# A change to a kernel

A Trainium2 kernel in raw Bass. Each change is traced through the code before it is run; then its result is given, and at the end why.

## The inputs

The reference program's inputs, by name, type and shape:

~~~text
x: float32 [6250, 256]
src: int32 [100000]
dst: int32 [100000]
edge_attr_64: float32 [100000, 64]
L0_gnn_We: float32 [64, 256]
L0_gnn_be: float32 [256]
L0_gnn_W1: float32 [256, 256]
L0_gnn_b1: float32 [256]
L0_gnn_W2: float32 [256, 256]
L0_gnn_b2: float32 [256]
L0_gnn_gamma: float32 [256]
L0_gnn_beta: float32 [256]
L0_mix_ln1_w: float32 [256]
L0_mix_ln1_b: float32 [256]
L0_mix_Wx: float32 [256, 256]
L0_mix_bx: float32 [256]
L0_mix_Wq: float32 [32, 32]
L0_mix_Wk: float32 [32, 32]
L0_mix_Wv: float32 [32, 32]
L0_mix_Wo: float32 [256, 256]
L0_mix_bo: float32 [256]
L0_mix_ln2_w: float32 [256]
L0_mix_ln2_b: float32 [256]
L0_mix_W1: float32 [1024, 256]
L0_mix_b1: float32 [1024]
L0_mix_W2: float32 [256, 1024]
L0_mix_b2: float32 [256]
L0_ffn_W_gat: float32 [256, 16]
L0_ffn_att_src: float32 [4, 4]
L0_ffn_att_dst: float32 [4, 4]
L0_ffn_b_gat: float32 [16]
L0_ffn_ln_gamma: float32 [16]
L0_ffn_ln_beta: float32 [16]
L0_ffn_W1: float32 [4, 256, 512]
L0_ffn_b1: float32 [4, 512]
L0_ffn_W2: float32 [4, 512, 256]
L0_ffn_b2: float32 [4, 256]
L0_ffn_edge_index: int32 [2, 131072]
~~~

## The kernel

This version passes the check below. Parts that the changes do not touch are left out, as marked.

~~~python
from contextlib import ExitStack
import concourse.bass as bass
from concourse import mybir
F32 = mybir.dt.float32
BF16 = mybir.dt.bfloat16
I32 = mybir.dt.int32
ALU = mybir.AluOpType
ACT = mybir.ActivationFunctionType
AX = mybir.AxisListType
P = 128
N = 6250
D = 256
KD = D // P
# ... lines 14 to 18 left out
HB = B // 2
# ... lines 20 to 37 left out
HID = 4 * D
# ... lines 39 to 48 left out
    def done(self, ins):
        ins.then_inc(self.sem, 1)
        self.n += 1
# ... lines 52 to 63 left out
def build(nc, A, out):
    with ExitStack() as ctx:
        def dram(name, shape, dt=F32):
            return nc.dram_tensor(name, shape, dt).ap()
        def sb(name, shape, dt=F32):
            return ctx.enter_context(nc.sbuf_tensor(name, shape, dt))
# ... lines 70 to 92 left out
        with ExitStack() as first:
            def early(name, shape, dt=F32):
                return first.enter_context(nc.sbuf_tensor(name, shape, dt))
            M["zT"] = early("zT_all", [P, KD, AGR])
# ... lines 97 to 102 left out
            M["lo"] = early("lo", [P, S1 * CB])
# ... lines 104 to 115 left out
def norm_and_indices(nc, A, M):
    ident, eps, xn, stat = M["ident"], M["eps"], M["xn"], M["stat"]
    with ExitStack() as ctx:
        def sb(name, shape, dt=F32):
            return ctx.enter_context(nc.sbuf_tensor(name, shape, dt))
# ... lines 121 to 149 left out
        with nc.Block() as block:
# ... lines 151 to 163 left out
            def _(act):
# ... lines 165 to 169 left out
                def evict(n, T):
                    for k in range(KD):
                        act.wait_ge(s_zt[k], n + 1)
                        nc.scalar.activation(M["zT"][:, k, n * G * P:(n * G + T) * P], ps_z[n % 2 * KD + k][:, 0:T * P], ACT.Copy).then_inc(s_zc[k], 1)
# ... lines 174 to 205 left out
            def _(dve):
# ... lines 207 to 223 left out
                nc.vector.memset(M["zT"][:, :, NP:], 0.0)
# ... lines 225 to 258 left out
def gine_windows(nc, A, M):
    NHI = NBIN // P
    with ExitStack() as ctx:
        def sb(name, shape, dt=F32):
            return ctx.enter_context(nc.sbuf_tensor(name, shape, dt))
        sem = semaphores(nc, ctx)
        ps_e = [ctx.enter_context(nc.psum_tensor(f"ps_e{h}", [W1E, HB * D], F32)) for h in range(2)]
        ps_a = ctx.enter_context(nc.psum_tensor("ps_a", [P, 2, 512], F32))
# ... lines 267 to 309 left out
        with nc.Block() as block:
# ... lines 311 to 334 left out
            def _(pe):
                pe.wait_ge(s_pre, 2)
                pe.matmul(ps_a[:, 0, 0:S1], first[:, :], M["dst1"][:, :].rearrange("e (s b) -> e s b", b=B)[:, :, 0], start=True, stop=True).then_inc(s_base, 1)
                pe.matmul(ps_cnt[:, :], zerob[:, 0:P], zerob[:, 0:NHI], start=True, stop=False, skip_group_check=True)
                pe.matmul(ps_a[:, 1, 0:D], zerob[:, 0:P], zerob[:, :], start=True, stop=True).then_inc(s_am[1], 1)
# ... lines 340 to 348 left out
                def step(i, q, more):
# ... lines 350 to 356 left out
                    pe.matmul(ps_a[:, q, 0:D], zerob[:, 0:P], zerob[:, :], start=True, stop=False, skip_group_check=True)
                    for h in range(2):
# ... lines 359 to 361 left out
                        for b in range(h * HB, h * HB + HB):
                            for c in range(KD):
                                t = pe.matmul(ps_a[:, q, c * P:(c + 1) * P], msg[:, q, b, c * P:(c + 1) * P], inwin[:, q, b, :],
# ... lines 365 to 375 left out
            def _(act):
# ... lines 377 to 387 left out
                nc.scalar.activation(M["deg"][:, :], ps_cnt[:, :], ACT.Copy).then_inc(s_all, 1)
                act.wait_ge(s_clr, 32)
            @block.vector
            def _(dve):
# ... lines 392 to 399 left out
                c.done(nc.vector.tensor_copy(base[:, :], ps_a[:, 0, 0:S1]))
# ... lines 401 to 406 left out
                c.done(nc.vector.memset(M["lo"][:, :], -1.0))
# ... lines 408 to 417 left out
                c.done(nc.vector.scalar_tensor_tensor(M["lo"][:, 0:S2 * B], M["hi"][:, 0:S2 * B], -float(P), M["dst2"][:, :], ALU.mult, ALU.add))
# ... lines 419 to 432 left out
                def add_window(k, q):
                    at = nc.values_load(basei[0:1, k], engines=[dve.engine], min_val=0, max_val=N - 1,
                                        skip_runtime_bounds_check_because="VectorE clamped it to these bounds")
                    here = M["zT"][:, :, bass.ds(at, P)]
                    nc.vector.tensor_tensor(here, ps_a[:, q, 0:D].rearrange("p (c n) -> p c n", c=KD), here, ALU.add).then_inc(s_agg, 1)
                stage(0)
                stage(1)
                with dve.Fori(0, S1 // 2) as i:
                    for q in range(2):
# ... lines 442 to 449 left out
                        nc.vector.tensor_tensor(hot_lo[:, q, :, :], ps_io[:, None, :].broadcast_to([P, CB, P]),
                                                M["lo"][:, cols][:, :, None].broadcast_to([P, CB, P]), ALU.is_equal).then_inc(s_hot, 1)
# ... lines 452 to 464 left out
def gine_rest(nc, A, M):
    with ExitStack() as ctx:
        def sb(name, shape, dt=F32):
            return ctx.enter_context(nc.sbuf_tensor(name, shape, dt))
        sem = semaphores(nc, ctx)
        ps_e = [ctx.enter_context(nc.psum_tensor(f"ps_er{h}", [W1E, HB * D], F32)) for h in range(2)]
        ps_a = ctx.enter_context(nc.psum_tensor("ps_ar", [W1E, HB * D], F32))
        we = sb("we_r", [ED + 1, D])
        before = sb("before", [W1E, W1E])
# ... lines 474 to 505 left out
        with nc.Block() as block:
# ... lines 507 to 519 left out
            def _(pool):
# ... lines 521 to 532 left out
                def scatter(i, q):
                    pool.wait_ge(s_si, i * 2 + (q + 1))
                    for b in range(B):
# ... lines 536 to 539 left out
                        elif q == 1:
# ... lines 541 to 559 left out
            def _(pe):
                pe.wait_ge(s_w, 32)
                pe.wait_ge(s_ones, 1)
                with pe.Fori(0, S1 // 2) as i:
                    for q in range(2):
# ... lines 565 to 572 left out
                        for h in range(2):
                            pe.wait_ge(s_msg, k + (h + 1))
                            pe.wait_ge(s_agg, k + h)
                            for b in range(HB):
                                t = pe.matmul(ps_a[:, b * D:(b + 1) * D], same[:, q, h * HB + b, :], msg[:, h * HB + b, :], start=True, stop=True)
                            t.then_inc(s_am[q], 1)
            @block.scalar
            def _(act):
                with act.Fori(0, S1 // 2) as i:
                    for q in range(2):
# ... lines 583 to 586 left out
                        for h in range(2):
# ... lines 588 to 590 left out
                            nc.scalar.activation(agg[:, q, h * HB:(h + 1) * HB, :].rearrange("p b d -> p (b d)"), ps_a[:, :], ACT.Copy).then_inc(s_agg, 1)
# ... lines 592 to 666 left out
def add_table(nc, M):
    with ExitStack() as ctx:
# ... lines 669 to 674 left out
        with nc.Block() as block:
# ... lines 676 to 697 left out
            def _(dve):
                for n in range(NT):
                    dve.wait_ge(s_turn, n + 1)
                    here = M["zT"][:, :, n * P:(n + 1) * P]
# ... lines 702 to 707 left out
def mixer_context(nc, A, M):
    xn, stat, ident = M["xn"], M["stat"], M["ident"]
    HD = 32
    with ExitStack() as ctx:
        def sb(name, shape, dt=F32):
            return ctx.enter_context(nc.sbuf_tensor(name, shape, dt))
# ... lines 714 to 752 left out
        s_sub = [sem(f"s_sub{b}") for b in range(2)]
# ... lines 754 to 757 left out
        with nc.Block() as block:
# ... lines 759 to 785 left out
            def _(pe):
                pe.wait_ge(s_w, 64)
                pe.wait_ge(s_bd, 16 * 3 * P // HD)
                def turn(j, b, T):
                    i = j * 2 + b
                    pe.wait_ge(s_y, i + 1)
                    pe.wait_ge(s_yc, KD * i)
                    for t in range(T):
                        for k in range(KD):
                            m = pe.transpose(ps_y[:, k, t * P:(t + 1) * P], y[:, t, k * P:(k + 1) * P], ident[:, :])
                    m.then_inc(s_yt, 1)
# ... lines 797 to 811 left out
                over_groups_ahead(pe, [turn], first)
                pe.wait_ge(s_z, 1)
                pe.matmul(ps_c[:, :, :].rearrange("p c n -> p (c n)"), zer[:, 0:P], zer[:, :], start=True, stop=False, skip_group_check=True)
                def second(j, b, T):
# ... lines 816 to 826 left out
                    for t in range(T):
                        pe.wait_ge(s_sub[t % 2], i * 2 + t // 2)
# ... lines 829 to 837 left out
            def _(act):
                act.dma_start(M["zT_dram"], M["zT"][:, :, 0:NP]).then_inc(s_zst, 16)
# ... lines 840 to 854 left out
                def second(j, b, T):
                    i = j * 2 + b
                    for t in range(T):
                        act.wait_ge(s_sub[t % 2], i * 2 + (t // 2 + 1))
# ... lines 859 to 862 left out
            def _(dve):
# ... lines 864 to 892 left out
                def second(j, b, T):
                    i = j * 2 + b
                    for t in range(T):
                        dve.wait_ge(s_kv[t % 2], i * 2 + (t // 2 + 1))
                        dve.wait_ge(s_c, i * G)
                        nc.vector.tensor_tensor(ke[:, t, :, :], ps_kv[t % 2][:, :, 0:P], top[:, :, :], ALU.subtract).then_inc(s_sub[t % 2], 1)
# ... lines 899 to 905 left out
class Steps:
    def __init__(self, eng, sem, turn, per, base=0):
        self.eng, self.sem, self.turn, self.per, self.base, self.n = eng, sem, turn, per, base, 0
    def done(self, ins):
        ins.then_inc(self.sem, 1)
        self.n += 1
    def last(self):
        self.eng.wait_ge(self.sem, self.base + self.turn * self.per + self.n)
# ... lines 914 to 938 left out
        T, nT = G if i < NG else 1, G if n < NG else 1
        body(i // 2, i % 2, T, *[(lambda f=f: f(n // 2, n % 2, nT)) if n <= NG else (lambda: None) for f in ahead])
def over_groups_ahead(eng, ahead, body):
    def turn(j, b, T, nT):
        nj, nb = (j, 1) if b == 0 else (j + 1, 0)
        body(j, b, T, *[(lambda f=f: f(nj, nb, nT)) if nT else (lambda: None) for f in ahead])
    for f in ahead:
        f(0, 0, G)
    with eng.Fori(0, NG // 2 - 1) as j:
        for b in range(2):
            turn(j, b, G, G)
    turn(NG // 2 - 1, 0, G, G)
    turn(NG // 2 - 1, 1, G, 1)
    turn(NG // 2, 0, 1, 0)
def nodes_and_order(nc, A, M):
    xn, ident = M["xn"], M["ident"]
    HM = D // 32
    KH = HID // P
    NHI = NBIN // P
    C = E2 // P
    H = C // 2
    LC = 10
# ... lines 961 to 963 left out
    assert 1 << LC == C and 1 << LP == P
    assert FIRST + LP < NG
    with ExitStack() as ctx:
        def sb(name, shape, dt=F32):
            return ctx.enter_context(nc.sbuf_tensor(name, shape, dt))
# ... lines 969 to 973 left out
        mw2 = sb("mw2", [P, KH, D])
# ... lines 975 to 978 left out
        mb1 = sb("mb1", [P, KH])
# ... lines 980 to 983 left out
        zT = sb("zT", [P, KD, G * P])
        sT = sb("sT", [P, 2, KD, G * P])
        g1 = sb("g1", [P, KD, G * P])
# ... lines 987 to 994 left out
        hid = sb("hid", [P, KH, G * P])
# ... lines 996 to 1002 left out
        ps_a = ctx.enter_context(nc.psum_tensor("ps_a2", [P, KD, G * P], F32))
        ps_h = ctx.enter_context(nc.psum_tensor("ps_h", [P, G * P], F32))
        ps_t = ctx.enter_context(nc.psum_tensor("ps_kt", [P, H], F32))
        key = sb("key", [P, 2, C])
# ... lines 1007 to 1029 left out
        s_sub = sem("s_sub2")
        s_qe = sem("s_qe")
        s_q = sem("s_q")
        s_g1 = sem("s_g1")
        s_g1c = sem("s_g1c")
        s_qt = sem("s_qt")
        s_qtc = sem("s_qtc")
        s_go = sem("s_go")
# ... lines 1038 to 1043 left out
        s_or = sem("s_or")
# ... lines 1045 to 1049 left out
        s_m1 = sem("s_m1")
# ... lines 1051 to 1066 left out
        s_key = sem("s_key")
# ... lines 1068 to 1075 left out
        def ends_of_turn(n, back):
            u = LC * (LC + 1) // 2 % 2
            for r in range(1, n + 1):
                if r < n or back:
                    u = (1 - u + r) % 2
                if r < n:
                    u = (1 - u + LC) % 2
# ... lines 1083 to 1085 left out
        with nc.Block() as block:
            @block.sync
            def _(sp):
                for x in range(2):
                    sp.dma_start(key[:, x, :].bitcast(I32), A["ei"][x].rearrange("(p c) -> p c", p=P)).then_inc(s_ends[x], 16)
# ... lines 1091 to 1098 left out
                def move(j, b, T):
                    i = j * 2 + b
                    sp.wait_ge(s_st[b], 16 * j)
                    sp.dma_start(xm[:, b, :, 0:T * P], M["xm_dram"][:, :, bass.ds(i * (G * P), T * P)]).then_inc(s_xm[b], 16)
                    rows = T * P if T == G else LAST
                    sp.dma_start(sT[:, b, :, 0:T * P], M["zT_dram"][:, :, bass.ds(i * (G * P), T * P)]).then_inc(s_sT[b], 16)
                    if T == 1:
                        sp.wait_ge(s_clear, 1)
                    r = P if T == G else LAST
                    sp.wait_ge(s_gt[b], j)
                    sp.dma_start(xr[0:r, b, 0:T, :], A["x"][bass.ds(i * (G * P), rows), :].rearrange("(t p) d -> p t d", p=r)).then_inc(s_xr[b], 16)
                over_groups(sp, move)
                sp.wait_ge(s_list, 1)
                sp.dma_start(M["order"].rearrange("(p c) o -> p (c o)", p=P), key[:, 0, :].bitcast(I32)).then_inc(s_put, 16)
                sp.wait_ge(s_put, 16)
            @block.gpsimd
            def _(pool):
                nc.gpsimd.memset(lower[:, :], 1.0).then_inc(s_pool, 1)
                nc.gpsimd.iota(pidx[:, :], pattern=[[0, 1]], base=0, channel_multiplier=1).then_inc(s_const, 1)
                pool.wait_ge(s_pool, 1)
                nc.gpsimd.affine_select(out=lower[:, :], in_=lower[:, :], compare_op=ALU.is_gt, fill=0.0,
                                        base=0, pattern=[[1, P]], channel_multiplier=-1).then_inc(s_const, 1)
                pool.wait_ge(s_w, 16 * 17)
                def ahead(j, b, T):
                    if T == 1:
                        pool.wait_ge(s_gt[0], NG // 2)
                        nc.gpsimd.memset(xr[:, 0, 0, :], 0.0).then_inc(s_clear, 1)
                def group(j, b, T, after):
                    i = j * 2 + b
                    c = Steps(pool, s_poolg, i, 2 + G)
                    after()
                    pool.wait_ge(s_rs, i + 1)
                    pool.sem_inc(s_pass2, 1)
                    for t in range(T):
                        c.done(nc.gpsimd.tensor_scalar(hg[:, t, :], hg[:, t, :], mv[:, 0, t, 0:1], rs[:, 0, t:t + 1], ALU.subtract, ALU.mult))
                    c.last()
                    c.done(nc.gpsimd.tensor_tensor(hg[:, 0:T, :], hg[:, 0:T, :], gg[:, None, :].broadcast_to([P, T, D]), ALU.mult))
                    c.last()
                    c.done(nc.gpsimd.tensor_tensor(hg[:, 0:T, :], hg[:, 0:T, :], gb[:, None, :].broadcast_to([P, T, D]), ALU.add))
                    c.last()
                    pool.wait_ge(s_xr[b], j * 16 + 16)
                    nc.gpsimd.tensor_tensor(hg[:, 0:T, :], hg[:, 0:T, :], xr[:, b, 0:T, :], ALU.add).then_inc(s_gt[b], 1)
                    c.end(T == G)
                over_groups_ahead(pool, [ahead], group)
                pool.wait_ge(s_start, 1)
                nc.gpsimd.partition_all_reduce(M["most"][:, 1:2], M["most"][:, 0:1], P, bass.bass_isa.ReduceOp.max).then_inc(s_pool, 1)
            @block.tensor
            def _(pe):
                pe.wait_ge(s_const, 2)
                pe.wait_ge(s_set, 1)
                pe.matmul(ps_t[:, 0:NHI], lower[:, :], M["deg"][:, :], start=True, stop=True)
                pe.matmul(ps_t[:, NHI:2 * NHI], ones[:, :], M["deg"][:, :], start=True, stop=True).then_inc(s_off, 1)
                pe.wait_ge(s_w, 16 * 17)
                def turn_keys(i, back, h):
                    n = i - FIRST + (0 if back else 1)
                    if not 1 <= n <= LP:
                        return
                    pe.wait_ge((s_across if back else s_ready)[h], n)
                    m = turn_no(n, back, h)
                    pe.wait_ge(s_start, 1)
                    if m:
                        pe.wait_ge(s_copied, m)
                    u = ends_of_turn(n, back)[0]
                    for g in range(H // P):
                        t = pe.transpose(ps_t[:, g * P:(g + 1) * P], key[:, u, h * H + g * P:h * H + (g + 1) * P], ident[:, :])
                    t.then_inc(s_turned, 1)
                def turn(dst, src, T, s):
                    for t in range(T):
                        for k in range(KD):
                            m = pe.transpose(dst[:, k, t * P:(t + 1) * P], src[:, t, k * P:(k + 1) * P], ident[:, :])
                    m.then_inc(s, 1)
                def queries(j, b, T):
                    i = j * 2 + b
                    pe.wait_ge(s_xm[b], j * 16 + 16)
                    pe.wait_ge(s_ytc, i)
                    for t in range(T):
                        for k in range(KD):
                            o = t * D + k * P
                            m = pe.matmul(ps_a[:, o // (G * P), o % (G * P):o % (G * P) + P], xm[:, b, k, t * P:(t + 1) * P], M["wq"][:, :], start=True, stop=True)
                    m.then_inc(s_ql, 1)
# ... lines 1179 to 1193 stand in the diff
                        for k in range(KD):
                            m = pe.matmul(ps_n[:, t, :], zT[:, k, t * P:(t + 1) * P], mix[:, k, :], start=(k == 0), stop=(k == KD - 1))
                    m.then_inc(s_o, 1)
                def second(j, b, T):
                    i = j * 2 + b
                    pe.wait_ge(s_or, i + 1)
                    for t in range(T):
                        for k in range(KD):
                            m = pe.matmul(ps_n[:, t, :], g1[:, k, t * P:(t + 1) * P], gw2[:, k, :], start=(k == 0), stop=(k == KD - 1))
                    m.then_inc(s_go, 1)
                def group(j, b, T, queries_next, front_next, second_next):
                    i = j * 2 + b
                    w = T * P
                    turn_keys(i, 1, 0)
                    pe.wait_ge(s_y2, i + 1)
                    pe.wait_ge(s_x3c, i)
                    turn(ps_a, y2, T, s_yt)
                    pe.wait_ge(s_ytc, i + 1)
                    pe.wait_ge(s_g1c, i + 1)
                    for c in range(KH):
                        if c == 2:
                            turn_keys(i, 1, 1)
                        pe.wait_ge(s_ge, KH * i + max(c - 1, 0))
                        for k in range(KD):
                            m = pe.matmul(ps_m[c % 2][:, 0:w], mw1[:, k, c * P:(c + 1) * P], zT[:, k, 0:w], start=(k == 0), stop=(k == KD - 1))
                        m.then_inc(s_m1, 1)
                    queries_next()
                    pe.wait_ge(s_ge, KH * i + KH)
                    pe.wait_ge(s_gr, i + 1)
                    for t in range(T):
                        if t >= 2:
                            turn_keys(i, 0, t - 2)
                        for c in range(KH):
                            m = pe.matmul(ps_n[:, t, :], hid[:, c, t * P:(t + 1) * P], mw2[:, c, :], start=(c == 0), stop=(c == KH - 1))
                    m.then_inc(s_m2, 1)
                    front_next()
                    pe.wait_ge(s_x3, i + 1)
                    turn(ps_a, y2, T, s_x3t)
                    second_next()
                    pe.wait_ge(s_x3c, i + 1)
                    for t in range(T):
                        for k in range(KD):
                            m = pe.matmul(ps_h[:, t * HC:(t + 1) * HC], x3T[:, b, k, t * P:(t + 1) * P], wgat[:, k, :], start=(k == 0), stop=(k == KD - 1))
                    m.then_inc(s_h, 1)
                for k in range(KD):
                    m = pe.transpose(ps_h[:, k * P:(k + 1) * P], M["kv"][:, k, :], ident[:, :])
                m.then_inc(s_kvt, 1)
                pe.wait_ge(s_kvc, 1)
                for k in range(KD):
                    m = pe.matmul(ps_n[:, k, :], kvt[:, k, :], wo[:, k, :], start=True, stop=True)
                m.then_inc(s_mix, 1)
                pe.wait_ge(s_mixc, 1)
                over_groups_unrolled([queries, front, second], group)
            @block.scalar
            def _(act):
                def copy_keys(i, back, h):
                    n = i - FIRST + (0 if back else 1)
                    if not 1 <= n <= LP:
                        return
                    act.wait_ge(s_turned, turn_no(n, back, h) + 1)
                    u = ends_of_turn(n, back)[1]
                    nc.scalar.activation(key[:, u, h * H:(h + 1) * H], ps_t[:, :], ACT.Copy).then_inc(s_copied, 1)
                def queries(j, b, T):
                    act.wait_ge(s_sub, j * 2 + (b + 1))
                    nc.scalar.activation(q[:, 0:T, :], q[:, 0:T, :], ACT.Exp).then_inc(s_qe, 1)
# ... lines 1259 to 1274 stand in the diff
                    copy_keys(i, 1, 0)
                    act.wait_ge(s_yt, i + 1)
                    for k in range(KD):
                        m = nc.scalar.activation(zT[:, k, 0:w], ps_a[:, k, 0:w], ACT.Identity, bias=l2b[:, k:k + 1], scale=l2w[:, k:k + 1])
                    m.then_inc(s_ytc, 1)
                    for c in range(KH):
                        if c == 2:
                            copy_keys(i, 1, 1)
                        act.wait_ge(s_m1, KH * i + (c + 1))
                        nc.scalar.activation(hid[:, c, 0:w], ps_m[c % 2][:, 0:w], ACT.Gelu, bias=mb1[:, c:c + 1]).then_inc(s_ge, 1)
                    queries_next()
                    copy_keys(i, 0, 0)
                    copy_keys(i, 0, 1)
                    front_next()
                    act.wait_ge(s_x3t, i + 1)
                    act.wait_ge(s_st[b], 16 * j)
                    for k in range(KD):
                        m = nc.scalar.activation(x3T[:, b, k, 0:w], ps_a[:, k, 0:w], ACT.Copy)
                    m.then_inc(s_x3c, 1)
                    act.wait_ge(s_x3c, i + 1)
                    act.dma_start(M["x3T_dram"][:, :, bass.ds(i * (G * P), w)], x3T[:, b, :, 0:w]).then_inc(s_st[b], 16)
                act.wait_ge(s_w, 16 * 17)
                act.wait_ge(s_kvt, 1)
                nc.scalar.activation(kvt[:, :, :].rearrange("p k n -> p (k n)"), ps_h[:, 0:KD * P], ACT.Copy).then_inc(s_kvc, 1)
                act.wait_ge(s_mix, 1)
                nc.scalar.activation(mix[:, :, :], ps_n[:, 0:KD, :], ACT.Copy).then_inc(s_mixc, 1)
                over_groups_unrolled([queries, front], group)
                act.wait_ge(s_st[0], 16 * (NG // 2 + 1))
                act.wait_ge(s_st[1], 16 * (NG // 2))
                act.wait_ge(s_rows, 1)
                act.dma_start(M["row_dram"].rearrange("(t p) c -> p t c", p=P), M["rows"][:, :, :]).then_inc(s_row, 16)
                act.wait_ge(s_row, 16)
            @block.vector
            def _(dve):
                z = Chain(dve, s_set)
                k = Chain(dve, s_key)
                done = [0, 0]
                def half(u, h):
                    return key[:, u, h * H:(h + 1) * H]
                def sign(at, by):
                    return nc.vector.tensor_scalar(at, at, by, None, ALU.mult)
                def pairs(x, d):
                    x = x.rearrange("p (m t d) -> p m t d", t=2, d=d)
                    return x[:, :, 0, :], x[:, :, 1, :]
                def within(u, h, d, end=None):
                    a, b = pairs(half(u, h), d)
                    lo, up = pairs(half(1 - u, h), d)
                    dve.wait_ge(s_key, done[h])
                    k.done(nc.vector.tensor_tensor(lo, a, b, ALU.min))
                    last = nc.vector.tensor_tensor(up, a, b, ALU.max)
                    if end is not None:
                        last.then_inc(end, 1)
# ... lines 1327 to 1337 stand in the diff
                    z.last()
                    dve.wait_ge(s_off, 1)
                    z.done(nc.vector.tensor_copy(tot[:, 0, 1:NHI], ps_t[:, NHI:2 * NHI - 1]))
                    z.last()
                    w, u = 1, 0
                    while w < NHI:
                        z.done(nc.vector.tensor_copy(tot[:, 1 - u, 0:w], tot[:, u, 0:w]))
                        z.done(nc.vector.tensor_tensor(tot[:, 1 - u, w:NHI], tot[:, u, w:NHI], tot[:, u, 0:NHI - w], ALU.add))
                        z.last()
                        w, u = 2 * w, 1 - u
                    z.done(nc.vector.tensor_tensor(M["off"][:, :], ps_t[:, 0:NHI], tot[:, u, :], ALU.add))
                    z.done(nc.vector.tensor_reduce(M["most"][:, 0:1], M["deg"][:, 0:NT], AX.X, ALU.max))
                    z.last()
                    dve.sem_inc(s_start, 1)
                    z.done(nc.vector.tensor_scalar(reachf[:, :], M["off"][0:1, NT:NT + 1], float(SLOTS - 1), float(E2 - 1), ALU.add, ALU.min))
                    z.last()
                    z.done(nc.vector.tensor_scalar(M["reach"][:, :], reachf[:, :], float(R3 * P * MB), None, ALU.max))
                def keys():
                    dst, src = key[:, 1, :].bitcast(I32), key[:, 0, :].bitcast(I32)
                    dve.wait_ge(s_ends[1], 16)
                    dve.wait_ge(s_ends[0], 16)
                    z.done(nc.vector.tensor_scalar(dst, dst, float(KEYTOP), None, ALU.add))
                    z.done(nc.vector.tensor_scalar(src, src, float(N - 1), None, ALU.min))
                    dve.wait_ge(s_const, 2)
                    for i in range(LP):
                        z.done(nc.vector.tensor_single_scalar(bit[:, i:i + 1], pidx[:, :], LP - 1 - i, ALU.logical_shift_right))
                    z.last()
                    z.done(nc.vector.tensor_single_scalar(dst, dst, 13, ALU.logical_shift_left))
                    z.done(nc.vector.scalar_tensor_tensor(sgn[:, 1:LP], bit[:, 0:LP - 1], -2.0, bit[:, 1:LP], ALU.mult, ALU.add))
                    z.done(nc.vector.tensor_copy(sgn[:, 0:1], bit[:, 0:1]))
                    z.last()
                    z.done(nc.vector.tensor_tensor(src, dst, src, ALU.bitwise_or))
                    z.done(nc.vector.tensor_scalar(sgn[:, :], sgn[:, :], -2.0, 1.0, ALU.mult, ALU.add))
                    z.last()
                    top = LP - 1
                    z.done(nc.vector.tensor_copy(flip[:, 0:1], sgn[:, top:LP]))
                    z.done(nc.vector.tensor_scalar(flip[:, 1:2], sgn[:, top:LP], -1.0, None, ALU.mult))
                    for n in range(1, LP):
                        z.done(nc.vector.tensor_tensor(flip[:, 1 + n:2 + n], sgn[:, LP - n:LP - n + 1], sgn[:, top - n:LP - n], ALU.mult))
                    z.done(nc.vector.tensor_copy(flip[:, 1 + LP:2 + LP], sgn[:, 0:1]))
                    z.last()
# ... lines 1379 to 1405 stand in the diff
                            k.done(sign(half(u, h), flip[:, h:h + 1]))
                        else:
                            sign(half(u, h), flip[:, 2:3]).then_inc(s_ready[h], 1)
                        done[h] = k.n
                def across(n, h):
                    u = ends_of_turn(n, 0)[1]
                    dve.wait_ge(s_copied, turn_no(n, 0, h) + 1)
                    for j in reversed(range(n)):
                        within(u, h, 1 << j, s_across[h] if j == 0 else None)
                        u = 1 - u
                def along(n):
                    u = ends_of_turn(n, 1)[1]
                    dve.wait_ge(s_copied, turn_no(n, 1, 1) + 1)
# ... lines 1419 to 1426 stand in the diff
                            dve.wait_ge(s_key, done[h])
                            sign(half(u, h), flip[:, 2 + n:3 + n]).then_inc(s_ready[h], 1)
                    else:
                        dve.wait_ge(s_key, max(done))
                        nc.vector.tensor_tensor(key[:, 0, :].bitcast(I32), key[:, u, :].bitcast(I32), low13[:, 0:1].broadcast_to([P, C]), ALU.bitwise_and).then_inc(s_list, 1)
                def while_queries(i):
                    if i == 0:
                        level(4, 0, 4)
                        level(5, 0, 1)
                    elif i == 1:
                        level(6, 2, 6)
                        level(7, 0, 4)
                    elif i == 2:
                        level(8, 3, 8)
                        level(9, 0, 2)
                    elif i == 3:
                        level(10, 0, 6)
                    elif i == FIRST:
                        level(10, 6, 10)
                    elif 1 <= i - FIRST <= LP:
                        along(i - FIRST)
                def while_hidden(i):
                    if i == 0:
                        level(5, 1, 5)
                    elif i == 1:
                        level(7, 4, 7)
                    elif i == 2:
                        level(9, 2, 6)
                    elif 1 <= i - FIRST + 1 <= LP:
                        across(i - FIRST + 1, 0)
                def while_attention(i):
                    if i == 0:
                        level(6, 0, 2)
                    elif i == 1:
                        level(8, 0, 3)
                    elif i == 2:
                        level(9, 6, 9)
                    elif 1 <= i - FIRST + 1 <= LP:
                        across(i - FIRST + 1, 1)
                z.done(nc.vector.memset(ones[:, :], 1.0))
                offsets()
                keys()
                for n in range(1, 4):
                    level(n, 0, n)
                dve.wait_ge(s_w, 16 * 17)
                def softmax(j, b, T):
                    i = j * 2 + b
                    c = Steps(dve, s_dve, i, 3)
                    logits = ps_a[:, :, :].rearrange("p k (m s) -> p (k m) s", s=32)[:, 0:T * HM, :]
                    qh = q[:, 0:T, :].rearrange("p t (m s) -> p (t m) s", s=32)
                    n = T * HM
                    dve.wait_ge(s_ql, i + 1)
                    c.done(nc.vector.tensor_reduce(qm[:, 0:n], logits, AX.X, ALU.max))
                    c.last()
                    dve.wait_ge(s_qt, i)
                    nc.vector.tensor_tensor(qh, logits, qm[:, 0:n, None].broadcast_to([P, n, 32]), ALU.subtract).then_inc(s_sub, 1)
                    dve.wait_ge(s_qe, i + 1)
                    c.done(nc.vector.tensor_reduce(qs[:, 0:n], qh, AX.X, ALU.add))
                    c.last()
                    c.done(nc.vector.reciprocal(qs[:, 0:n], qs[:, 0:n]))
                    c.last()
                    nc.vector.tensor_tensor(qh, qh, qs[:, 0:n, None].broadcast_to([P, n, 32]), ALU.mult).then_inc(s_q, 1)
                    c.end(T == G)
                def moments(x, n, c, T):
                    for t in range(T):
                        c.done(nc.vector.bn_stats(bst[:, n, t, :], x[:, t, :]))
                    c.last()
                    dve.sem_inc(s_pass2, 1)
                    for t in range(T):
                        c.done(nc.vector.bn_aggr(mv[:, n, t, :], bst[:, n, t, :]))
                    c.last()
                def front(j, b, T):
                    i = j * 2 + b
                    here = bass.ds(i * G, T)
                    c = Steps(dve, s_dvef, i, 1 + 2 * G + RSQRT_STEPS)
                    dve.wait_ge(s_o, i + 1)
                    nc.vector.tensor_tensor(h[:, 0:T, :], ps_n[:, 0:T, :], bo[:, None, :].broadcast_to([P, T, D]), ALU.add).then_inc(s_or, 1)
                    dve.wait_ge(s_or, i + 1)
                    c.done(nc.vector.tensor_tensor(h[:, 0:T, :], h[:, 0:T, :], xn[:, here, :], ALU.add))
                    c.last()
# ... lines 1507 to 1562 left out
def gat_edges_and_experts(nc, A, M):
    R = R3
    KE = EH // P
    with ExitStack() as ctx:
        def sb(name, shape, dt=F32):
            return ctx.enter_context(nc.sbuf_tensor(name, shape, dt))
# ... lines 1569 to 1585 left out
        s_go = sem("s_go4")
# ... lines 1587 to 1593 left out
        with nc.Block() as block:
# ... lines 1595 to 1645 left out
            def _(pe):
                pe.wait_ge(s_w, 16 * (3 * NE + 1))
                def group(j, b, T):
                    i = j * 2 + b
                    w = T * P
                    def up(e):
# ... lines 1652 to 1665 left out
                    up(0)
                    for e in range(NE):
                        if e + 1 < NE:
                            up(e + 1)
# ... lines 1670 to 1672 left out
            def _(act):
                act.wait_ge(s_w, 16 * (3 * NE + 1))
                def group(j, b, T):
# ... lines 1676 to 1679 left out
                    for e in range(NE):
                        if e >= 2:
                            act.wait_ge(s_n[b], j * NE + (e - 1))
                        elif b == 1:
                            act.wait_ge(s_n[0], j * NE + (NE + e - 1))
                        elif T == G:
# ... lines 1686 to 1703 left out
def attend_and_combine(nc, A, M, out):
    K = SLOTS
    EB = NG // 2
    with ExitStack() as ctx:
        def sb(name, shape, dt=F32):
            return ctx.enter_context(nc.sbuf_tensor(name, shape, dt))
# ... lines 1710 to 1752 left out
        s_sub = sem("s_sub5")
# ... lines 1754 to 1759 left out
        s_go = sem("s_go5")
# ... lines 1761 to 1764 left out
        with nc.Block() as block:
# ... lines 1766 to 1774 left out
            def _(act):
                with act.Fori(0, rounds(act)) as turn:
                    def group(j, b, T):
                        act.wait_ge(s_sub, turn * (NG + 1) + (j * 2 + (b + 1)))
# ... lines 1779 to 1791 left out
            def _(pool):
                nc.gpsimd.iota(slot[:, :], pattern=[[1, K]], base=0, channel_multiplier=0).then_inc(s_iota, 1)
                with pool.Fori(0, rounds(pool)) as turn:
                    pool.wait_ge(s_round, turn + 1)
                    pool.sem_inc(s_go, 1)
                    def load(j, b, T):
                        i = turn * (NG + 1) + (j * 2 + b)
                        pool.wait_ge(s_read[b], turn * (NG // 2 + 1 - b) + j)
# ... lines 1800 to 1808 left out
            def _(dve):
# ... lines 1810 to 1827 left out
                with dve.Fori(0, rounds(dve)) as turn:
                    s = Steps(dve, s_dr, turn, 4)
# ... lines 1830 to 1832 left out
                    dve.wait_ge(s_round, turn + 1)
# ... lines 1834 to 1838 left out
                    def group(j, b, T):
                        n = j * 2 + b
                        i = turn * (NG + 1) + n
                        here = bass.ds(n * G, T)
                        full = 12 + G
                        s = Steps(dve, s_dl, n, full, base=turn * (NG * full + full + 1 - G))
                        row = el[:, b, 0:T, :].rearrange("p t (k c) -> p t k c", c=ROWC)
                        le = e[:, 0:T, 0:K, :]
                        dve.wait_ge(s_el[b], turn * (16 * (NG // 2 * G + 1 - b)) + j * (16 * G) + 16 * T)
# ... lines 1848 to 1858 left out
                        nc.vector.tensor_tensor(le, le, mn[:, 0:T, None, :].broadcast_to([P, T, K, HEADS]), ALU.subtract).then_inc(s_sub, 1)
# ... lines 1860 to 1873 left out
                        dve.wait_ge(s_read[b], turn * (NG // 2 + 1 - b) + (j + 1))
# ... lines 1875 to 1985 left out
~~~

## The check

Each version is built for the chip and then run in the instruction-level simulator with its race detector on. The run must end, and the outputs must be finite and agree with the reference within bounds. A version can fail by a data race, a semaphore race, a deadlock, NaN or inf, wrong values, a read of memory that it has not written, or a refusal by the build. The simulator fills memory that was never written with NaN and refuses most reads of bytes that still belong to an earlier tile.

## Change 1, to the kernel above

~~~diff
--- before.py
+++ after.py
@@ -1179,15 +1179,14 @@
                 def front(j, b, T):
                     i = j * 2 + b
                     w = T * P
+                    pe.wait_ge(s_q, i + 1)
+                    turn(ps_a, q, T, s_qt)
                     pe.wait_ge(s_sT[b], j * 16 + 16)
                     pe.wait_ge(s_ge, KH * i)
-                    pe.wait_ge(s_sub, i + 1)
                     for o in range(KD):
                         for k in range(KD):
                             m = pe.matmul(ps_m[o][:, 0:w], gw1[:, k, o * P:(o + 1) * P], sT[:, b, k, 0:w], start=(k == 0), stop=(k == KD - 1))
                     m.then_inc(s_g1, 1)
-                    pe.wait_ge(s_q, i + 1)
-                    turn(ps_a, q, T, s_qt)
                     pe.wait_ge(s_qtc, i + 1)
                     pe.wait_ge(s_mr, i)
                     for t in range(T):
@@ -1259,16 +1258,16 @@
                 def front(j, b, T):
                     i = j * 2 + b
                     w = T * P
+                    act.wait_ge(s_qt, i + 1)
+                    act.wait_ge(s_m1, KH * i)
+                    for k in range(KD):
+                        m = nc.scalar.activation(zT[:, k, 0:w], ps_a[:, k, 0:w], ACT.Copy)
+                    m.then_inc(s_qtc, 1)
                     act.wait_ge(s_g1, i + 1)
                     act.wait_ge(s_go, i)
                     for k in range(KD):
                         m = nc.scalar.activation(g1[:, k, 0:w], ps_m[k][:, 0:w], ACT.Relu, bias=gb1[:, k:k + 1])
                     m.then_inc(s_g1c, 1)
-                    act.wait_ge(s_qt, i + 1)
-                    act.wait_ge(s_m1, KH * i)
-                    for k in range(KD):
-                        m = nc.scalar.activation(zT[:, k, 0:w], ps_a[:, k, 0:w], ACT.Copy)
-                    m.then_inc(s_qtc, 1)
                 def group(j, b, T, queries_next, front_next):
                     i = j * 2 + b
                     w = T * P
@@ -1327,11 +1326,15 @@
                     else:
                         k.done(last)
                     done[h] = k.n
+                def whole(u, d):
+                    a, b = pairs(key[:, u, :], d)
+                    lo, up = pairs(key[:, 1 - u, :], d)
+                    dve.wait_ge(s_key, max(done))
+                    k.done(nc.vector.tensor_tensor(lo, a, b, ALU.min))
+                    k.done(nc.vector.tensor_tensor(up, a, b, ALU.max))
+                    done[0] = done[1] = k.n
                 def between(u):
-                    dve.wait_ge(s_key, max(done))
-                    k.done(nc.vector.tensor_tensor(half(1 - u, 0), half(u, 0), half(u, 1), ALU.min))
-                    k.done(nc.vector.tensor_tensor(half(1 - u, 1), half(u, 0), half(u, 1), ALU.max))
-                    done[0] = done[1] = k.n
+                    whole(u, H)
                 def offsets():
                     z.done(nc.vector.memset(low13[:, :], NBIN - 1))
                     z.done(nc.vector.memset(tot[:, :, :], 0.0))
@@ -1379,27 +1382,24 @@
                 def level(level, first, last):
                     u = level * (level - 1) // 2 % 2
                     if level == 1:
-                        for h in range(2):
-                            odd = half(0, h).rearrange("p (m t d) -> p m t d", t=2, d=2)[:, :, 1, :]
-                            k.done(sign(odd, -1.0))
-                            done[h] = k.n
+                        k.done(sign(key[:, 0, :].rearrange("p (m t d) -> p m t d", t=2, d=2)[:, :, 1, :], -1.0))
+                        done[0] = done[1] = k.n
                     for j in reversed(range(level)):
                         if first <= level - 1 - j < last:
-                            if 1 << j == H:
-                                between(u)
-                            else:
-                                for h in range(2):
-                                    within(u, h, 1 << j)
+                            whole(u, 1 << j)
                         u = 1 - u
                     if last < level:
                         return
+                    if level <= LC - 3:
+                        dve.wait_ge(s_key, max(done))
+                        x = key[:, u, :].rearrange("p (m s t d) -> p m s t d", s=2, t=2, d=1 << level)
+                        k.done(sign(x[:, :, 0, 1, :], -1.0))
+                        k.done(sign(x[:, :, 1, 0, :], -1.0))
+                        done[0] = done[1] = k.n
+                        return
                     for h in range(2):
                         dve.wait_ge(s_key, done[h])
-                        if level <= LC - 3:
-                            x = half(u, h).rearrange("p (m s t d) -> p m s t d", s=2, t=2, d=1 << level)
-                            k.done(sign(x[:, :, 0, 1, :], -1.0))
-                            k.done(sign(x[:, :, 1, 0, :], -1.0))
-                        elif level == LC - 2:
+                        if level == LC - 2:
                             w = (1 - h) * (H // 2)
                             k.done(sign(half(u, h)[:, w:w + H // 2], -1.0))
                         elif level == LC - 1:
@@ -1419,8 +1419,7 @@
                     between(u)
                     u = 1 - u
                     for j in reversed(range(LC - 1)):
-                        for h in range(2):
-                            within(u, h, 1 << j)
+                        whole(u, 1 << j)
                         u = 1 - u
                     if n < LP:
                         for h in range(2):
~~~

### Trace

1. Hunks in order.
   - PE `front`: the transposes of `q` into `ps_a` (semaphore `s_qt`) move ahead of the `gw1` matmuls into `ps_m` (`s_g1`). The wait on `s_sub` goes, and the wait on `s_q` moves up.
   - ACT `front`: the `ps_a` to `zT` copy (`s_qtc`) moves ahead of the Relu from `ps_m` into `g1` (`s_g1c`).
   - DVE: the new `whole(u, d)` works on all C columns of `key`, and `between` becomes `whole(u, H)`.
   - `level`: sign flips and merge steps now cover both halves at once, with `done[0] = done[1] = k.n`.
   - `along`: the steps after `between` use `whole`.

2. PE `front`, removed wait on `s_sub`. Could the transposes overwrite logits in `ps_a` that DVE still reads? The chain for i = 0 is as follows. DVE subtracts (`s_sub` = 1), ACT waits for that and runs Exp (`s_qe` = 1), DVE waits for `s_qe` and later increments `s_q`. PE now starts with `pe.wait_ge(s_q, i + 1)`, so the subtraction is complete. The same holds for i = 1 and for the last group with T = 1. The stronger wait replaces the weaker one.

3. `ps_m` in `front`. The previous readers are the Gelus of group i-1, and `pe.wait_ge(s_ge, KH * i)` still stands before the matmuls: 0 for i = 0, 8 for i = 1. `sT` is still guarded by `s_sT[b]`. In `group`, `pe.wait_ge(s_g1c, i + 1)` still stands before `mw1` writes `ps_m`, so the Relu has read it.

4. Does the swap deadlock? PE issues the transposes, then `gw1`, then waits on `s_qtc`. ACT waits on `s_qt`, copies, then waits on `s_g1`. Both follow the same order. `act.wait_ge(s_m1, KH * i)` needs the matmuls of group i-1, issued by PE before `front_next`. `act.wait_ge(s_go, i)` needs `second(i-1)`, which precedes. No cycle appears.

5. `zT`. ACT writes it after `s_m1` reaches KH*i, so the old `mw1` reads are over. PE reads it in the `mix` matmuls after `pe.wait_ge(s_qtc, i + 1)`. That wait directly covers the copy.

6. `g1`. The writer is the Relu in ACT `front`, marked by `s_g1c`. The reader is PE `second`: `pe.matmul(ps_n[:, t, :], g1[:, k, ...], gw2...)`, whose only wait is `pe.wait_ge(s_or, i + 1)`. Which chain orders the Relu before this read?
   - Before the change the Relu stood ahead of the copy on ACT. The Trainium skill's page on PSUM calls the ScalarE queue strict FIFO, so the copy's `s_qtc` increment came behind the Relu, and PE's wait on `s_qtc` in `front` carried it.
   - Now `s_qtc` is incremented by the copy, and the Relu comes after it. That wait says nothing about the Relu.

7. Does `s_or` carry it another way? It is incremented by the DVE add in `front`, after `dve.wait_ge(s_o, i + 1)`. `s_o` is incremented by the `mix` matmuls of PE. Those need `s_qtc` at i + 1 and `s_mr` at i. For i = 0, `s_mr` is waited at 0. The chain is copy, `mix` matmuls, `s_o`, DVE add, `s_or`, `second`. The Relu of the same turn is nowhere in it. The prior softmax on DVE waits on `s_ql`, `s_qt` at i and `s_qe`, all of which precede the Relu.

8. Does another PE wait on `s_g1c` come first? The only printed one is in `group`. The body of `over_groups_unrolled` is left out; in its sibling `over_groups_ahead`, each ahead function runs for group 0 before the loop, so `second(0)` would run before `group(0)`. The body of `group` shows the steady case in print: `group(0)` waits for `s_g1c` at 1, then calls `front_next()` for group 1, waits `s_x3` at 1, transposes, and calls `second_next()`. `second(1)` reads what Relu 1 writes, which would need `s_g1c` at 2. The `s_x3c` wait that would follow Relu 1 on ACT stands after `second_next()`. `s_x3` at 1 concerns DVE work of group 0.

9. Can the accesses truly overlap? After the copy, ACT has two Relus of 512 columns, preceded by waits on `s_g1` and `s_go`. PE at that time runs the `mix` matmuls and DVE one add of 1024 columns. Real timing may often let the Relu win, but no semaphore holds `second` back. A race detector judges the missing order. The DVE lines from 1507 on are left out; they follow the `s_or` increment within `front`, so for the same turn they cannot add to it. A later middle trip, i = 7, is alike: `s_g1c` is known at 7 and the read needs 8.

10. The reverse direction on `g1`: Relu i+1 overwrites after `act.wait_ge(s_go, i + 1)`, which follows `second(i)`. That side closes.

11. DVE `whole`. With C = 1024 and H = 512, `whole(u, 512)` yields m = 1 and the pairs are exactly the two halves, so `between` is unchanged. For d = 1 to 256 no pair crosses the half line, because 2d divides 512. Min and max land as before. Each step waits on `max(done)`, which is the count after both previous instructions, so both reads of `key[:, u]` and writes of `key[:, 1-u]` are ordered.

12. Signs in `level`. For level ≤ 7, the period 4·2^level is at most 512, so the whole-width pattern equals two half patterns. Level 1's first flip covers odd pairs of the whole width, and `done` is set for both. Levels 8 to 10 keep the per-half path, with both `done` entries valid.

13. `along`. It waits on `s_copied` for `turn_no(n, 1, 1) + 1`, the second half's copy, before `between`, as printed. ACT's copies precede in order. The later `whole` calls follow `max(done)`, and the flips that signal `s_ready[h]` still wait on `done[h]`.

14. Weighing. The sorting rewrite holds in value and order. The `front` swap takes away the only ordering from the ACT write of `g1` to the PE read in `second`. It exists on every turn, from the first. Wrong values or a read of unwritten `g1` would need a slow Relu; the unordered pair exists on every schedule, so a data race on `g1` is the expected first report.

Verdict before the run: it fails with a data race (chance of passing: 6 in 100).

### Result

The version failed with a data race.

~~~text
RaceCondition: Single-core race (core 0)
READ(g1) without proper synchronization with prior op WRITE(g1) which is Activation instruction #338, but this READ is only synchronized with Activation instructions through #337.
Prior Instruction I-5250 : ACT Activation wait:S[s_go]>=0 out=[dt.float32@g1_set:[[1024, 128], [1, 512]]] in=[dt.float32@ps_m0_set:[[512, 128], [1, 512]], dt.float32@gb1_set:[[2, 128], [1, 1]], 1, 0] func=ActivationFunctionType.Relu 
Current Instruction I-3426 :  PE Matmult wait:S[s_or]>=1 out=[dt.float32@ps_n_set:[[1024, 128], [1, 256]]] in=[dt.float32@gw2_set:[[512, 128], [1, 256]], dt.float32@g1_set:[[1024, 128], [1, 128]]] start_tensor_calc=True stop_tensor_calc=False tile_size=(128, 128) tile_position=(0, 0) 
~~~

## Trying a fix

Steps 6 and 8 found it. The `READ(g1)` is PE Matmult I-3426 in `second`, waiting only for `S[s_or]>=1`; the `WRITE(g1)` is Relu I-5250, Activation #338. PE is synchronized through #337, one short. `second` must itself wait for `s_g1c`.

~~~diff
--- before.py
+++ after.py
@@ -1197,4 +1197,5 @@
                     i = j * 2 + b
                     pe.wait_ge(s_or, i + 1)
+                    pe.wait_ge(s_g1c, i + 1)
                     for t in range(T):
                         for k in range(KD):
~~~

The wait covers both Relus of the same turn, since the second carries the increment. It also puts the next `s_go` increment after ACT's wait on `s_go`. No cycle appears: the Relu needs `s_g1` from `front`, already issued on PE, and `s_go` from the previous `second`. ACT's wait on `s_x3t` follows the Relu. The sorting rewrite, untested past this race, and the left-out lines remain the main risk. Chance of passing: 90 in 100.

The patched version passed the check.

The pass confirms that the wait on `s_g1c` supplies the missing order and that no cycle follows in the simulator; the patched version was not run on a chip. It cures the fault and keeps both the swap and the sorting rewrite. PE gives up only starting the `gw2` matmuls before the Relus end. The wait on `s_g1c` in `group` likely adds nothing now; no run tested its removal or the sorting hunks alone.

## Why change 1 failed

The rule comes from the Trainium skill's architecture overview: engines are ordered only through semaphores. In the passing kernel the Relu stood before the copy on ACT, so PE's wait on `s_qtc` carried it. On a chip PE could likewise read `g1` before ACT has written it, giving old or partial values; the two Relus may often finish during the `mix` matmuls and the DVE add, but nothing guarantees it. The chip was not run.

The trace in hindsight. The forecast was right. Step 6 decided it by comparing what `s_qtc` covered before and after the swap, and step 7 found no other carrier through `s_or`. Step 8 leaned on the sibling `over_groups_ahead` for the unprinted `over_groups_unrolled`; the message confirms an unordered read in the first turn. Step 9 left open whether the Relu wins in time, and the result does not measure that; the detector reports the missing order. The findings on the sorting rewrite in steps 11 to 13 are borne out for the simulator by the patched version, which keeps `whole`.

To carry over. When two producers on one engine are swapped, list every consumer that relied on the later one's semaphore to cover the earlier one, and check that each still waits, directly or through a chain, on the producer whose bytes it reads.
